# A change to a kernel

A Trainium2 kernel in raw Bass. Each change is traced through the code before it is run; then its result is given, and at the end why.

## The inputs

From the reference program:

~~~python
kernel_name = 'mk_xattn_ffn_d2_seqx_r4_e822e7'
~~~

The reference program's inputs, by name, type and shape:

~~~text
x: float32 [16, 512, 256]
ctx_1024: float32 [16, 64, 256]
mask_SxS2_bk0: bool [512, 64]
mask_BxS2_bk1: bool [16, 64]
L0_xattn_Wq: float32 [256, 256]
L0_xattn_bq: float32 [256]
L0_xattn_Wk: float32 [256, 256]
L0_xattn_bk: float32 [256]
L0_xattn_Wv: float32 [256, 256]
L0_xattn_bv: float32 [256]
L0_xattn_Wo: float32 [256, 256]
L0_xattn_bo: float32 [256]
L0_ffn_Wr: float32 [256, 8]
L0_ffn_br: float32 [8]
L0_ffn_W_up: float32 [4, 256, 682]
L0_ffn_b_up: float32 [4, 682]
L0_ffn_W_down: float32 [8, 682, 256]
L0_ffn_b_down: float32 [8, 256]
L1_xattn_wq: float32 [256, 256]
L1_xattn_bq: float32 [256]
L1_xattn_wk: float32 [256, 256]
L1_xattn_bk: float32 [256]
L1_xattn_wv: float32 [256, 256]
L1_xattn_bv: float32 [256]
L1_xattn_wo: float32 [256, 256]
L1_xattn_bo: float32 [256]
L1_ffn_Wg: float32 [8, 256, 256]
L1_ffn_Wu: float32 [8, 256, 256]
L1_ffn_Wd: float32 [8, 256, 256]
L1_ffn_Wr: float32 [256, 8]
L1_ffn_temperature: float32 [1]
~~~

## The kernel

This version passes the check below. Parts that the changes do not touch are left out, as marked.

~~~python
import math
from contextlib import ExitStack
import numpy as np
import concourse.bass as bass
from concourse import mybir
F32 = mybir.dt.float32
F32R = mybir.dt.float32r
BF16 = mybir.dt.bfloat16
F16 = mybir.dt.float16
I32 = mybir.dt.int32
U8 = mybir.dt.uint8
ALU = mybir.AluOpType
# ... lines 13 to 15 left out
B, S, D = 16, 512, 256
SK = 64
H, DH = 16, 16
KC = D // P
TT = S // P
HH = H // KC
NP = H // 2
NT = B * TT
VW = DH + 1
# ... lines 25 to 29 left out
ROWS = 2 * DH
# ... lines 31 to 37 left out
def after(eng, sem, value):
    if not isinstance(value, int) or value > 0:
        eng.wait_ge(sem, value)
class Semaphores:
# ... lines 42 to 46 left out
    def clear(self, pool):
        for sem in self.taken:
# ... lines 49 to 56 left out
    def sem(self, name):
        return self.const["sems"].take(f"{self.phase}_{name}")
# ... lines 59 to 71 left out
def layernorm_stats(dve, xs, parts, stats, mv, rstd, tmp, sem, start, passed, before=()):
# ... lines 73 to 86 left out
    cols = slice(parts[0] * TT, (parts[-1] + 1) * TT)
# ... lines 88 to 107 left out
def unread(pe, out, ident16, n):
    for k in range(n):
        pe.matmul(out, ident16[:, :], ident16[:, :].unsqueeze(1).to_broadcast([P, 4, P]), start=True, stop=True)
# ... lines 111 to 114 left out
def constant_parts(sc, const):
# ... lines 116 to 119 left out
    keyf = sc.sb("keysel_f", [P, 2, SK])
# ... lines 121 to 125 left out
    def selectors(pool):
# ... lines 127 to 130 left out
        pool.affine_select(out=headmask[:, :], in_=headmask[:, :], compare_op=ALU.is_ge, fill=0.0, base=0,
                           pattern=[[-DH, HH]], channel_multiplier=1).then_inc(made, 1)
        pool.affine_select(out=keyf[:, :, :], in_=keyf[:, :, :], compare_op=ALU.not_equal, fill=1.0, base=0,
                           pattern=[[0, 2], [-1, SK]], channel_multiplier=1).then_inc(made, 1)
        v = negf[:, :, :].rearrange("p c (a k) -> p (c a) k", a=2)
        for j in range(PAIR_ROWS):
            pool.affine_select(out=v, in_=v, compare_op=ALU.not_equal, fill=-1.0, base=-ROWS * j,
                               pattern=[[-1, 2 * KC], [0, SK]], channel_multiplier=1).then_inc(made, 1)
            pool.wait_ge(made, 6 + j)
        pool.affine_select(out=keyf[:, :, :], in_=keyf[:, :, :], compare_op=ALU.not_equal, fill=1.0, base=-SK,
                           pattern=[[0, 2], [-1, SK]], channel_multiplier=1).then_inc(made, 1)
        pool.affine_select(out=headmask[:, :], in_=headmask[:, :], compare_op=ALU.is_ge, fill=0.0, base=DH - 1,
                           pattern=[[DH, HH]], channel_multiplier=-1).then_inc(made, 1)
# ... lines 144 to 150 left out
    return dict(identity=identity, selectors=selectors, ident_made=ident_made, made=made, made_all=12 + PAIR_ROWS)
def alloc_shared(nc, ctx):
    sc = Scope(nc, ctx, "shared")
    shared = {"ctxT": sc.sb("ctxT", [P, KC, B, 2, SK], side="right")}
    for n in ("wk", "wv", "wq", "wo"):
        shared[n] = sc.sb(n, [P, KC, D], side="right")
    shared["bv"] = sc.sb("bv_bcast", [P, D], side="right")
    shared["bias"] = sc.sb("bias", [P, E], side="right")
# ... lines 159 to 161 left out
    shared["same_e"] = sc.sb("same_e", [P, E, CHUNKS], F16, side="right")
    shared["cand"] = sc.sb("cand", [P, 1], I32, side="right")
    return shared
def setup_parts(sc, const, kv, w, psum, v_bank, V_BANKS, shared, layer):
    BH = B // 2
    ctxT, wk, wv, bv, wq, wo = (shared[n] for n in ("ctxT", "wk", "wv", "bv", "wq", "wo"))
    ctx_in = sc.sb("ctx_in", [P, B * SK // P, D]) if layer == 0 else None
    ctx_loaded, wk_loaded, wv_loaded = sc.sem("ctx_loaded"), sc.sem("wk_loaded"), sc.sem("wv_loaded")
    qo_loaded = sc.sem("qo_loaded")
    small_loaded = sc.sem("small_loaded")
# ... lines 172 to 177 stand in the diff
    if w["mask"] is not None:
        mask32, pad32 = sc.sb("mask_u8", [P, S // 4], I32), sc.sb("pad_u8", [P, B // 4], I32)
        rows32, pads32 = sc.sb("rows_u8", [P, TT, SK // 4], I32), sc.sb("pads_u8", [P, B, SK // 4], I32)
    SMALL = (5 if layer == 0 else 4) * 16
    def load(sp, first_rows=None, more_rows=None):
        if layer == 0:
            sp.dma_start(ctx_in[:, :, :], w["ctx"].rearrange("(n p) d -> p n d", p=P)).then_inc(ctx_loaded, 16)
            first_rows()
            sp.dma_start(wk[:, :, :], w["wk"].rearrange("(c p) d -> p c d", p=P)).then_inc(wk_loaded, 16)
            more_rows()
            sp.dma_start(wv[:, :, :], w["wv"].rearrange("(c p) d -> p c d", p=P)).then_inc(wv_loaded, 16)
            sp.dma_start(bv[:, :], w["bv"].partition_broadcast(P)).then_inc(small_loaded, 16)
# ... lines 190 to 197 left out
        if w["mask"] is not None:
            for a in range(2):
                sp.dma_start(mask32[a * SK:(a + 1) * SK, :], w["mask"]).then_inc(mask_loaded, 16)
                sp.dma_start(pad32[a * SK:(a + 1) * SK, :], w["pad"]).then_inc(mask_loaded, 16)
# ... lines 202 to 205 left out
    def clear(pool):
        pool.memset(kv["wr"][:, :, :], 0.0).then_inc(wr_cleared, 1)
        pool.memset(kv["v"][:, :, :, :], 0.0).then_inc(v_cleared, 1)
        pool.wait_ge(v_cleared, 1)
        pool.memset(kv["v"][:, :, :, DH:DH + 1], 1.0).then_inc(v_cleared, 1)
        pool.wait_ge(v_cleared, 2)
    def turn_context(pe):
# ... lines 213 to 219 left out
    def keys(pe, i):
# ... lines 221 to 228 left out
    def values(pe, b):
# ... lines 230 to 232 left out
        if v_bank >= 4 and b < V_BANKS:
            pe.wait_ge(k_out, v_bank - 4 + b + 1)
        if b >= V_BANKS:
            pe.wait_ge(v_out, 2 * (b - V_BANKS + 1))
        for c in range(KC):
            v = pe.matmul(psum[:, v_bank + b % V_BANKS, 0:D], ctxT[:, c, b, :, :], wv[:, c, :], start=(c == 0), stop=(c == KC - 1))
        v.then_inc(v_made, 1)
    def context_out(act):
        for n in range(2 * KC):
            act.wait_ge(turned, n + 1)
            act.activation(ctxT[:, n // 2, (n % 2) * BH:(n % 2 + 1) * BH, 0, :],
                           psum[:, n, :].rearrange("p (b k) -> p b k", k=SK), ACT.Copy).then_inc(turned_out, 1)
    def high_parts(act):
        act.wait_ge(small_loaded, SMALL)
        for m in range(KC):
            for n in range(2):
                act.wait_ge(k_made, 2 * m + n + 1)
                act.activation(kv["kT_hi"][:, m, n * 512:(n + 1) * 512], psum[:, 4 + 2 * m + n, :], ACT.Identity,
                               bias=kv["bk"][:, m:m + 1]).then_inc(k_hi, 1)
        if layer == 0:
            act.wait_ge(qo_loaded, 32)
        act.activation(kv["wq_hi"][:, :, :], wq[:, :, :], ACT.Copy).then_inc(split_hi, 1)
        act.activation(kv["wo_hi"][:, :, :], wo[:, :, :], ACT.Copy).then_inc(split_hi, 1)
    def context_twice(dve):
        for n in range(2 * KC):
            dve.wait_ge(turned_out, n + 1)
            dve.tensor_copy(ctxT[:, n // 2, (n % 2) * BH:(n % 2 + 1) * BH, 1, :],
                            psum[:, n, :].rearrange("p (b k) -> p b k", k=SK)).then_inc(turned_twice, 1)
    def keys_out(dve, i):
# ... lines 262 to 264 left out
        m, cols = i // 2, slice(i % 2 * 512, (i % 2 + 1) * 512)
        dve.scalar_tensor_tensor(kv["kT_lo"][:, m, cols], psum[:, 4 + i, :], kv["bk"][:, m:m + 1],
                                 kv["kT_hi"][:, m, cols].bitcast(F32), ALU.add, ALU.subtract).then_inc(k_out, 1)
    def query_rest(dve):
# ... lines 269 to 271 left out
        dve.tensor_tensor(kv["wq_lo"][:, :, :], wq[:, :, :], kv["wq_hi"][:, :, :].bitcast(F32), ALU.subtract).then_inc(split_lo, 1)
    def output_rest(dve):
        dve.tensor_tensor(kv["wo_lo"][:, :, :], wo[:, :, :], kv["wo_hi"][:, :, :].bitcast(F32), ALU.subtract).then_inc(split_lo, 1)
# ... lines 275 to 278 left out
        dve.tensor_scalar(kv["mask_rows"][:, :, :], rows32[:, :, :].bitcast(U8), BIG, -BIG, ALU.mult, ALU.add)
        dve.tensor_copy(kv["mask"][:, :], mask32[:, :].bitcast(U8))
    def key_pads(dve):
        dve.tensor_scalar(kv["pad"][:, :], pad32[:, :].bitcast(U8), BIG, None, ALU.mult)
    def values_out(dve, b):
        if b == 0:
            dve.wait_ge(v_cleared, 2)
        dve.wait_ge(v_made, b + 1)
        for a in range(2):
            rows = slice(a * SK, (a + 1) * SK)
# ... lines 289 to 295 stand in the diff
def router_scores(sc, const, logits, psum, shared, br, w_next):
    names = ("bias", "top", "total", "score", "by_e", "turned", "same_e", "cand")
    bias, top, total, score, by_e, turned, same_e, cand = (shared[n] for n in names)
    bias_loaded, next_loaded = sc.sem("bias_loaded"), sc.sem("next_loaded")
    step, centred, exps = sc.sem("score_step"), sc.sem("centred"), sc.sem("score_exps")
    all_by_e, by_e_turned, groups_made = sc.sem("all_by_e"), sc.sem("by_e_turned"), sc.sem("groups_made")
    PARTS = (slice(0, (B - 3) * TT), slice((B - 3) * TT, NT))
    def load_bias(sp):
        sp.dma_start(bias[:, :], br.partition_broadcast(P)).then_inc(bias_loaded, 16)
    def load_next(sp, v_out, split_lo):
        sp.wait_ge(v_out, 2 * B)
        sp.wait_ge(split_lo, 2)
        for n in ("wk", "wv", "wq", "wo"):
            sp.dma_start(shared[n][:, :, :], w_next[n].rearrange("(c p) d -> p c d", p=P)).then_inc(next_loaded, 16)
        sp.dma_start(shared["bv"][:, :], w_next["bv"].partition_broadcast(P)).then_inc(next_loaded, 16)
# ... lines 311 to 329 left out
    def stages(dve):
# ... lines 331 to 336 left out
        def over_e(x):
            return x.unsqueeze(2).to_broadcast([P, x.shape[1], E])
        def centre(part):
# ... lines 340 to 343 left out
            then(dve.tensor_tensor(x, logits[:, tiles, :], bias[:, :].unsqueeze(1).to_broadcast([P, t.shape[1], E]), ALU.add))
# ... lines 345 to 362 left out
    return dict(load_bias=load_bias, load_next=load_next, all_loaded=all_loaded, same_expert=same_expert, exp=exp, turn=turn, stages=stages)
def attention(nc, const, kv, psum, src, dst, dst_normed, dst_turned, logits_all, setup_of=None, scores_of=None, opening_of=None):
    masked = kv["masked"]
    ident = const["ident"]
    with ExitStack() as ctx:
        sc = Scope(nc, ctx, kv["name"], const)
        x_in = sc.sb("x_in", [P, 2, TT, D])
        x_bias = sc.sb("x_bias", [P, 2, TT, D])
        x_new = sc.sb("x_new", [P, 2, TT, D])
        normed = sc.sb("normed", [P, TT, D])
        normed_new = sc.sb("normed_new", [P, 2, TT, D])
# ... lines 374 to 376 left out
        kb_hi, kb_lo = sc.sb("kb_hi", [P, 2, KC, 2, SK], F32R), sc.sb("kb_lo", [P, 2, KC, 2, SK], F32R)
        v_cur = sc.sb("v_cur", [P, 2, NP, SLOT])
        s_max = sc.sb("s_max", [P, TT, PAIR_ROWS, ROWS])
        maxT = sc.sb("maxT", [P, S], F32R)
        probs = sc.sb("probs", [P, NP, S])
# ... lines 382 to 391 left out
        mask_tok = sc.sb("mask_tok", [P, 2, TT, SK], BF16) if masked else None
# ... lines 393 to 416 left out
        setup = setup_of(sc) if setup_of else None
# ... lines 418 to 441 left out
        def _(sp):
            def load(b, p, half):
# ... lines 444 to 460 left out
            def body(b, p, half):
# ... lines 462 to 468 left out
                if there(b + 3):
                    load(b + 3, 1 - p, half + 1 + p)
# ... lines 471 to 481 left out
            if setup:
                setup["load"](sp, lambda: load(0, 0, 0), lambda: load(1, 1, 0))
            else:
                for b in range(2):
                    load(b, b, 0)
            load(2, 0, 1)
            if scored:
                scored["load_bias"](sp)
                scored["load_next"](sp, setup["v_out"], setup["split_lo"])
# ... lines 491 to 497 left out
        def _(pool):
            if setup:
                setup["identity"](pool)
                setup["clear"](pool)
# ... lines 502 to 509 left out
            def roots(b):
# ... lines 511 to 517 left out
                cols = slice(0 if ahead else TT, 2 * TT if new else TT)
# ... lines 519 to 527 left out
            def input_side(b, p, half):
# ... lines 529 to 540 left out
                after(pool, st_made, done(NP, b - 1, 0))
                own = const["evenodd"][:, :].unsqueeze(1).unsqueeze(3).to_broadcast([P, KC, 2, SK])
                for out, k in ((kb_hi, kv["kT_hi"]), (kb_lo, kv["kT_lo"])):
                    cols = k[:, :, bass.ds(b * SK, SK)].bitcast(F32).unsqueeze(2).to_broadcast([P, KC, 2, SK])
                    pool.tensor_tensor(out[:, p, :, :, :], cols, own, ALU.mult).then_inc(kb_ready, 1)
            def input_bias(b, p, half):
# ... lines 547 to 549 left out
                bo = kv["bo"][:, :].unsqueeze(1).to_broadcast([P, TT, D])
# ... lines 551 to 563 left out
            if setup:
                pool.wait_ge(setup["v_out"], 2 * B)
# ... lines 566 to 568 left out
        def _(pe):
# ... lines 570 to 576 left out
            def queries(b, p):
                pe.wait_ge(turned_lo, b + 1)
                for m in range(KC):
                    for c in range(KC):
                        cols = slice(m * P, (m + 1) * P)
# ... lines 582 to 584 left out
            def masks(p):
                for j in range(PAIR_ROWS):
                    pe.matmul(psum[:, 2 + j, :], const["ident16"][:, :],
                              mask_tok[:, p, :, :].unsqueeze(2).to_broadcast([P, TT, 2, SK]), start=True, stop=False)
            def maxima(b, p, c):
                pe.wait_ge(q_hi, done(KC, b, c + 1))
                if c == 0:
                    pe.wait_ge(kb_ready, done(2, b, 2))
                    after(pe, max_ready, b)
                    after(pe, exp_done, done(NP, b - 1, NP))
# ... lines 595 to 600 left out
                for t in range(TT):
                    for j in range(PAIR_ROWS):
                        rows = slice(j * ROWS, (j + 1) * ROWS)
                        m = pe.matmul(psum[:, 2 + j, t * P:(t + 1) * P], qT_hi[rows, p, c, t * P:(t + 1) * P],
                                      kb_hi[rows, p, c, :, :], start=not masked, stop=not masked or t == TT - 1)
# ... lines 606 to 614 left out
            def scores(b, p, c):
                if c == 0:
                    pe.wait_ge(q_lo, done(KC, b, KC))
                else:
                    pe.wait_ge(exp_done, done(NP, b, c * PAIR_ROWS))
                quarters = [(psum[:, 2 + j, :], slice(j * ROWS, (j + 1) * ROWS)) for j in range(PAIR_ROWS)]
                for out, rows in quarters:
                    pe.matmul(out, kb_hi[rows, p, c, :, :], qT_hi[rows, p, c, :], start=True, stop=False)
                for out, rows in quarters:
                    pe.matmul(out, kb_hi[rows, p, c, :, :], qT_lo[rows, p, c, :], start=False, stop=False)
                for out, rows in quarters:
                    pe.matmul(out, kb_lo[rows, p, c, :, :], qT_hi[rows, p, c, :], start=False, stop=False)
                if c == 0:
                    pe.wait_ge(max_ready, b + 1)
                for out, rows in quarters:
                    m = pe.matmul(out, const["negsel"][rows, c, :], maxT[rows, :], start=False, stop=not masked)
                    if not masked:
                        m.then_inc(st_made, 1)
                if masked:
                    for j, (out, rows) in enumerate(quarters):
                        keys = slice(j % 2 * SK, (j % 2 + 1) * SK)
                        pe.matmul(out, const["keysel"][keys, :, :], mask_cur[keys, p, :], start=False, stop=True).then_inc(st_made, 1)
            def weighted_values(b, p, r):
                pe.wait_ge(exp_done, done(NP, b, (r + 1) * PAIR_ROWS))
# ... lines 639 to 644 left out
                for a in range(2):
                    keys = slice(a * SK, (a + 1) * SK)
                    for q in range(PAIR_ROWS):
                        j = r * PAIR_ROWS + q
                        m = pe.matmul(psum[q * SLOT:(q + 1) * SLOT, 6 + a, :], v_cur[keys, p, j, :], probs[keys, j, :], start=True, stop=True)
                m.then_inc(av_made, 1)
            def turn_values(b, r):
                if r == 0:
                    pe.wait_ge(av_copied, done(2 * KC, b, 2 * KC))
                elif there(b + 1):
# ... lines 655 to 667 left out
            def outputs(b):
                pe.wait_ge(a_lo, done(KC, b, KC))
                for t in range(TT):
                    if t == 0:
                        after(pe, lg_out, b - 1)
                    for c in range(KC):
                        rows = slice(t * P, (t + 1) * P)
                        m = three_passes(pe, psum[:, 6 + t // 2, (t % 2) * D:(t % 2 + 1) * D], aT_hi[:, c, rows], aT_lo[:, c, rows],
# ... lines 676 to 748 left out
            def set_up_and_first():
                pe.wait_ge(setup["ident_made"], 2)
                setup["turn_context"](pe)
                for i in range(2 * KC):
                    setup["keys"](pe, i)
                pe.wait_ge(setup["turned_twice"], KC)
                turn_input(0, 0)
                for b in range(0, 4):
                    setup["values"](pe, b)
                pe.wait_ge(setup["split_lo"], 1)
                queries(0, 0)
                for b in range(4, 8):
                    setup["values"](pe, b)
                maxima(0, 0, 0)
                for b in range(8, 12):
                    setup["values"](pe, b)
                maxima(0, 0, 1)
                for b in range(12, B):
                    setup["values"](pe, b)
                pe.wait_ge(cleared, 1)
                pe.wait_ge(setup["v_out"], 2 * B)
                turn_maxima(0)
                pe.wait_ge(setup["made"], setup["made_all"])
                pe.wait_ge(setup["split_lo"], 2)
# ... lines 773 to 790 left out
        def _(act):
            def input_hi(b, p):
                act.wait_ge(turned, b + 1)
                after(act, q_made, done(KC, b, 0))
                act.activation(nT_hi[:, :, :], psum[:, 0:KC, :], ACT.Copy).then_inc(turned_hi, 1)
            def queries_hi(b, p, m):
                act.wait_ge(q_made, done(KC, b, m + 1))
                act.activation(qT_hi[:, p, m, :], psum[:, m, :], ACT.Identity, bias=kv["bq"][:, m:m + 1]).then_inc(q_hi, 1)
            def exps(b, pairs):
                if 0 in pairs:
                    after(act, av_made, done(KC, b, 0))
                for j in pairs:
                    act.wait_ge(st_made, done(NP, b, j + 1))
                    act.activation(probs[:, j, :], psum[:, 2 + j % PAIR_ROWS, :], ACT.Exp, scale=DH ** -0.5).then_inc(exp_done, 1)
            def values_copy(b, r):
                act.wait_ge(av_made, done(KC, b, r + 1))
                after(act, a_turned, b)
                after(act, lg_turned, b - 2)
                for a in range(2):
                    act.activation(av_raw[:, r, a, :], psum[:, 6 + a, :], ACT.Copy).then_inc(av_copied, 1)
            def maxima_copy(b):
                act.wait_ge(max_turned, b + 1)
                after(act, st_made, done(NP, b, 0))
                act.activation(maxT[:, :], psum[:, 7, :], ACT.Copy).then_inc(max_ready, 1)
            def new_copy(b, p, half, bank):
# ... lines 816 to 819 left out
                act.activation(newT[:, p, :, :], psum[:, bank:bank + KC, :], ACT.Copy).then_inc(new_out, 1)
            def input_norm(b, p):
                act.wait_ge(shifted, b)
                after(act, turned, b)
                for t in range(TT):
                    act.activation(normed[:, t, :], x_in[:, p, t, :], ACT.Identity, bias=shift[:, t:t + 1],
                                   scale=rstd[:, t:t + 1]).then_inc(norm_in, 1)
            def new_norm(b, p, half):
# ... lines 828 to 831 left out
                for t in range(TT):
                    act.activation(normed_new[:, p, t, :], x_new[:, p, t, :], ACT.Identity, bias=shift[:, TT + t:TT + t + 1],
                                   scale=rstd[:, TT + t:TT + t + 1]).then_inc(norm_out, 1)
            def logits_rows(b, bank):
                act.wait_ge(lg_made, b + 1)
                after(act, lg_turned, b)
                act.activation(by_row[:, :], psum[:, bank, 0:P], ACT.Copy).then_inc(lg_copied, 1)
            def attention_hi(b):
                act.wait_ge(a_turned, b + 1)
                after(act, o_made, done(KC, b, 0))
                for c in range(KC):
                    act.activation(aT_hi[:, c, :], psum[:, c, :], ACT.Copy).then_inc(a_hi, 1)
            def body(b, p, half):
# ... lines 845 to 857 left out
                values_copy(b, 0)
                if there(b + 1):
                    queries_hi(b + 1, 1 - p, 1)
                values_copy(b, 1)
# ... lines 862 to 884 left out
            if setup:
                setup["context_out"](act)
# ... lines 887 to 894 left out
        def _(dve):
            def mask_of(b, p):
                after(dve, st_made, done(NP, b - 1, 0))
                dve.tensor_scalar(mask_cur[:, p, :], kv["mask"][:, :], kv["pad"][:, bass.ds(b, 1)], -BIG,
                                  ALU.mult, ALU.add).then_inc(mask_ready, 1)
                pads = kv["pad_rows"][:, bass.ds(b, 1), :].to_broadcast([P, TT, SK])
# ... lines 901 to 920 left out
            def second_shift(col):
                cols = slice(col, col + TT)
# ... lines 923 to 930 left out
            def maxima(b, c, half):
# ... lines 932 to 935 left out
                s = psum[:, 2:2 + PAIR_ROWS, half * 2 * P:(half + 1) * 2 * P].rearrange("p j (t a k) -> p t j a k", a=2, k=SK)
                dve.tensor_reduce(s_max[:, 2 * half:2 * half + 2, :, 2 * c:2 * c + 2], s, AX.X, ALU.max).then_inc(s_taken, 1)
            def normalise(b, r):
# ... lines 939 to 942 left out
                dve.reciprocal(recip[:, r, :], av[:, :, DH]).then_inc(av_recip, 1)
                dve.wait_ge(av_recip, done(KC, b, r + 1))
                dve.tensor_tensor(att[:, r, :, :].rearrange("p t (n c) -> p (t n) c", c=DH), av[:, :, 0:DH],
                                  recip[:, r, :].unsqueeze(2).to_broadcast([P, NT // 2, DH]), ALU.mult).then_inc(av_taken, 1)
            def router_copy(b, bank):
                dve.wait_ge(lg_turned, b + 1)
                rows = psum[:, bank, P:2 * P].rearrange("p (t e) -> p t e", e=SLOT)[:, :, 0:E]
                dve.tensor_copy(logits_all[:, bass.ds(b * TT, TT), :], rows).then_inc(lg_out, 1)
# ... lines 951 to 957 left out
            def residual(b, p, half):
# ... lines 959 to 961 left out
                for n in range(KC):
                    dve.wait_ge(o_made, done(KC, b, n + 1))
                    tiles = slice(2 * n, 2 * n + 2)
                    dve.tensor_tensor(x_new[:, p, tiles, :], psum[:, 6 + n, :].rearrange("p (t d) -> p t d", d=D),
                                      x_bias[:, p, tiles, :], ALU.add).then_inc(x_ready, 1)
            def body(b, p, half):
# ... lines 968 to 988 left out
                for r in range(KC):
# ... lines 990 to 995 left out
                    elif ends:
# ... lines 997 to 1001 left out
                elif scored:
# ... lines 1003 to 1010 left out
            def last_copies(p):
                if dst_turned is not None:
                    dve.wait_ge(kept[p], 16 * (B // 2 - 1))
                for t in range(TT):
                    dve.wait_ge(tile_turned, t + 1)
                    rows = slice(t * P, (t + 1) * P)
                    dve.tensor_copy(newT[:, p, :, rows], psum[:, 4 + t % 2, 0:KC * P].rearrange("p (c s) -> p c s", c=KC)).then_inc(tile_out, 1)
# ... lines 1018 to 1046 left out
            if setup:
# ... lines 1048 to 1050 left out
                setup["query_rest"](dve)
                setup["output_rest"](dve)
            input_lo(0)
            if setup:
                for b in range(0, 4):
                    setup["values_out"](dve, b)
# ... lines 1057 to 1064 left out
            for c in range(KC):
                if setup:
                    for b in range(4 + 4 * c, 8 + 4 * c):
                        setup["values_out"](dve, b)
                for half in range(2):
                    maxima(0, c, half)
            if setup:
                for b in range(12, B):
                    setup["values_out"](dve, b)
            batches(dve, body, close)
def alloc_layer(sc, masked):
    kv = {"masked": masked, "name": sc.phase}
    for n in ("kT_hi", "kT_lo"):
        kv[n] = sc.sb(n, [P, KC, B * SK], F32R)
    for n in ("wq_hi", "wq_lo", "wo_hi", "wo_lo"):
        kv[n] = sc.sb(n, [P, KC, D], F32R)
    kv["v"] = sc.sb("v_aug", [P, B, NP, SLOT])
    kv["bo"] = sc.sb("bo_bcast", [P, D])
    kv["bk"], kv["bq"] = sc.sb("bk_col", [P, KC]), sc.sb("bq_col", [P, KC])
    kv["wr"] = sc.sb("wr_sb", [P, KC, SLOT])
    if masked:
        kv["mask"], kv["pad"] = sc.sb("mask_keep", [P, S], BF16), sc.sb("pad_keep", [P, B])
        kv["mask_rows"], kv["pad_rows"] = sc.sb("mask_rows", [P, TT, SK], BF16), sc.sb("pad_rows", [P, B, SK], BF16)
# ... lines 1088 to 1091 left out
HALF_E = E // 2
PER_LANE = TOPK // P
SETUP_LAG = 2
SLOT = 32
F = 682
GROUPS_UP = 4
FC = -(-F // P)
FR = F - (FC - 1) * P
ROW = D + E
# ... lines 1101 to 1120 left out
def route_expert_choice(nc, const, psum, shared, rows_dram, idx, signs, setup_of, past):
    with ExitStack() as ctx:
        sc = Scope(nc, ctx, "choice", const)
# ... lines 1124 to 1128 left out
        before, ones = sc.sb("before", [P, P], BF16), sc.sb("ones", [P, P], BF16)
# ... lines 1130 to 1147 left out
        setup = setup_of(sc)
        SETUP_ITEMS = 2 * KC + B
# ... lines 1150 to 1160 left out
        CHUNK_TILES = [(g, slice(t, t + CHUNK)) for g in range(2) for t in range(0, NT, CHUNK)]
        block = ctx.enter_context(nc.Block(no_gpsimd_drain=True))
        @block.sync
        def _(sp):
            setup["load"](sp)
            sp.dma_start(rows_dram.rearrange("(t p) r -> p t r", p=P)[:, :, D:ROW], score[:, :, :]).then_inc(scores_stored, 16)
            sp.wait_ge(scores_stored, 16)
        @block.gpsimd
        def _(pool):
            setup["clear"](pool)
# ... lines 1171 to 1174 left out
            pool.iota(high_no[:, :, :], pattern=[[1, SLOT], [0, HALF_E]], base=1, channel_multiplier=0, allow_small_or_imprecise_dtypes=True).then_inc(made, 1)
            pool.iota(lane_no[:, :], pattern=[[0, 1]], base=0, channel_multiplier=1, allow_small_or_imprecise_dtypes=True).then_inc(made, 1)
            pool.wait_ge(made, 6)
            pool.memset(keep_on[:, :, 0:1], 0.0).then_inc(made, 1)
            pool.affine_select(out=before[:, :], in_=before[:, :], compare_op=ALU.is_gt, fill=0.0, base=0,
                               pattern=[[1, P]], channel_multiplier=-1).then_inc(made, 1)
            for q in range(P // SLOT):
                pool.wait_ge(made, 8 + q)
                pool.iota(pos_no[q * SLOT:(q + 1) * SLOT, :, :], pattern=[[1, PER_LANE], [0, NT]], base=q * PER_LANE, channel_multiplier=SLOT,
                          allow_small_or_imprecise_dtypes=True).then_inc(made, 1)
# ... lines 1185 to 1193 stand in the diff
                act.wait_ge(low_made, n + 1)
                own = coded[:, g, tiles, :, :]
                act.activation(own, own, ACT.Copy, scale=lane_no[:, 0:1]).then_inc(lane_made, 1)
        @block.tensor
        def _(pe):
            for i in range(TOP_BIT + 1):
                pe.wait_ge(hit, i + 1)
                pe.matmul(psum[:, 1, 0:1], same_e[:, :, :], count[:, :], start=True, stop=True).then_inc(counted, 1)
                if i < 2 * KC:
                    setup["keys"](pe, i)
                elif i < SETUP_ITEMS:
                    setup["values"](pe, i - 2 * KC)
# ... lines 1206 to 1208 left out
            pe.wait_ge(setup["v_out"], 2 * B)
# ... lines 1210 to 1229 left out
        def _(dve):
            n = 0
            def then(instruction):
                nonlocal n
                instruction.then_inc(step, 1)
                n += 1
                dve.wait_ge(step, n)
            def over_t(x):
                return x.unsqueeze(2).to_broadcast([P, E, NT])
            for i in range(TOP_BIT + 1):
                dve.tensor_scalar(hits[:, :], turned[:, :, :].rearrange("p r q -> p (r q)"), cand[:, :].bitcast(F32), 0.0,
                                  ALU.is_ge, ALU.add, accum_out=count[:, :]).then_inc(hit, 1)
# ... lines 1242 to 1258 stand in the diff
                tried = 1 << (TOP_BIT - i)
                dve.tensor_scalar(drop[:, :], psum[:, 1, 0:1], float(TOPK), float(tried), ALU.is_lt, ALU.mult).then_inc(decided, 1)
                dve.wait_ge(decided, i * 2 + 1)
                dve.scalar_tensor_tensor(cand[:, :], cand[:, :], tried >> 1, drop[:, :], ALU.bitwise_or, ALU.bitwise_xor).then_inc(decided, 1)
                dve.wait_ge(decided, i * 2 + 2)
            dve.tensor_copy(limits[:, :], cand[:, :].bitcast(F32).to_broadcast([P, P])).then_inc(found_all, 1)
            dve.wait_ge(limits_turned, 1)
            then(dve.tensor_copy(thresh[:, :], psum[:, 1, 0:P]))
            dve.wait_ge(made, 8)
# ... lines 1268 to 1292 left out
            for g in range(2):
                own = slice(g * HALF_E, (g + 1) * HALF_E)
                dve.scalar_tensor_tensor(high[:, g, :, :].rearrange("p t i -> p i t"), part[:, own, :], 1.0, chosen[:, own, :],
# ... lines 1296 to 1300 left out
            for g, tiles in CHUNK_TILES:
                for out, x, no, made_sem in ((coded, low, low_no, low_made), (one_high, high, high_no, high_made)):
                    dve.tensor_tensor(out[:, g, tiles, :, :], x[:, g, tiles, :].unsqueeze(2).to_broadcast([P, CHUNK, SLOT, HALF_E]),
                                      no[:, :, :].unsqueeze(1).to_broadcast([P, CHUNK, SLOT, HALF_E]), ALU.is_equal).then_inc(made_sem, 1)
            dve.wait_ge(ends_made, 1)
            dve.wait_ge(made, 12)
            then(dve.tensor_tensor(passed_ends[:, :, :, :], ends[:, :, :].unsqueeze(2).to_broadcast([P, E, PER_LANE, NT]),
                                   pos_no[:, :, :].unsqueeze(1).to_broadcast([P, E, PER_LANE, NT]), ALU.is_le))
# ... lines 1309 to 1313 left out
            own = own_expert[:, :].unsqueeze(1).unsqueeze(1).to_broadcast([P, 2, SLOT, HALF_E])
            dve.tensor_tensor(lane_all[:, :, :, :], psum[:, 1:3, 0:P].rearrange("p g (s i) -> p g s i", i=HALF_E), own, ALU.mult).then_inc(own_made, 1)
# ... lines 1316 to 1325 left out
HT = HALF // P
GJ = 2 * EP
PAIRS = FC // 2
def expert_choice_mixture(nc, const, psum, idx, signs, x, x_normed, w_up, b_up, w_down):
    with ExitStack() as ctx:
        sc = Scope(nc, ctx, "moe", const)
        rows = sc.sb("rows", [P, GJ, HT, ROW])
        gates = sc.sb("gates", [P, GJ, HT])
        idx_get, idx_add = sc.sb("idx_get", [P, EP, 2 * HT], I32), sc.sb("idx_add", [P, EP, 2 * HT], I32)
        wu, wd = sc.sb("wu", [P, KC, FP]), sc.sb("wd", [P, FC, D])
        wu_hi, wu_lo = sc.sb("wu_hi", [P, KC, FP], F32R), sc.sb("wu_lo", [P, KC, FP], F32R)
        wd_hi, wd_lo = sc.sb("wd_hi", [P, EP, FC, D], F32R), sc.sb("wd_lo", [P, EP, FC - 1, D], F32R)
# ... lines 1338 to 1342 left out
        y = sc.sb("y", [P, 2, HT, D])
# ... lines 1344 to 1375 left out
        def _(pool):
            def pass_wait():
                pool.sem_inc(passed, 1)
            def gather(e, i, h):
# ... lines 1380 to 1389 left out
                for t in range(HT):
                    at = bass.IndirectOffsetOnAxis(ap=idx_get[:, i, h * HT + t:h * HT + t + 1], axis=0)
                    pool.indirect_dma_start(rows[:, i * 2 + h, t, :], None, x_normed, at, compute_op=ALU.bypass).then_inc(rows_in[i * 2 + h], 16)
# ... lines 1393 to 1418 left out
        def _(pe):
            def turn(g, j, q):
                pe.wait_ge(rows_in[j], q * (16 * HT) + 16 * HT)
                after(pe, xT_ready, g)
                for c in range(KC):
                    for t in range(HT):
                        m = pe.transpose(psum[:, c, t * P:(t + 1) * P], rows[:, j, t, c * P:(c + 1) * P], const["ident"][:, :])
                m.then_inc(turned, 1)
            def up(g, j, turn_next):
                p = j % 2
                pe.wait_ge(xT_ready, g + 1)
                for f in range(FC):
# ... lines 1431 to 1436 left out
                    cols = slice(f * P, (f + 1) * P)
# ... lines 1438 to 1441 left out
            def down(g, j):
                p, i = j % 2, j // 2
                pe.wait_ge(lo_made, done(PAIRS + 1, g, PAIRS + 1))
                for t in range(HT):
                    if t % 2 == 0:
                        pe.wait_ge(y_made, g * HT - (2 if t == 0 and j else 0))
                    rows_t = slice(t * P, (t + 1) * P)
                    out_t = psum[:, 6 + t // 2, (t % 2) * D:(t % 2 + 1) * D]
# ... lines 1450 to 1469 left out
        def _(act):
            def up_weights(q):
                act.wait_ge(wu_in, q * 32 + 32)
                act.activation(wu_hi[:, :, :], wu[:, :, :], ACT.Copy).then_inc(wu_hi_made, 1)
            def down_weights(e, i):
                act.wait_ge(wd_in, e * 16 + 16)
                for f in range(0, FC, 3):
                    act.activation(wd_hi[:, i, f:f + 3, :], wd[:, f:f + 3, :], ACT.Copy).then_inc(wd_hi_made, 1)
            def hidden(g, p, u):
                act.wait_ge(lo_made, g * (PAIRS + 1))
                for f in range(FC):
                    act.wait_ge(up_made, done(FC, g, f + 1))
                    act.activation(mid[:, f, :], psum[:, 2 + f % 4, :], ACT.Silu, bias=bu[:, f:f + 1]).then_inc(silu_made, 1)
                    if f % 2:
# ... lines 1484 to 1486 left out
                        if f < FC - 1:
                            act.activation(mid_hi[:, p, f - 1:f + 1, :], mid[:, f - 1:f + 1, :], ACT.Copy).then_inc(hi_made, 1)
                        else:
                            act.activation(mid_hi[:, p, f - 1, :], mid[:, f - 1, :], ACT.Copy).then_inc(hi_made, 1)
                            act.activation(mid_hi[0:PACKED, p, f, :], mid[0:PACKED, f, :], ACT.Copy, scale=sign[0:PACKED, 0:1]).then_inc(hi_made, 1)
# ... lines 1492 to 1504 left out
            for p in range(2):
                act.activation(mid_hi[96:P, p, FC - 1, :], sign[96:P, 0:1].to_broadcast([P - 96, HALF]), ACT.Copy).then_inc(cleared, 1)
# ... lines 1507 to 1509 left out
        def _(dve):
            def rows_lo(g, j, e, q):
                p = j % 2
                dve.wait_ge(rows_in[j], q * (16 * HT) + 16 * HT)
                dve.tensor_copy(gates[:, j, :], rows[:, j, :, bass.ds(e + D, 1)].rearrange("p t o -> p (t o)")).then_inc(gates_copied, 1)
# ... lines 1515 to 1529 left out
            def hidden_lo(g, p, u, rows_next):
                for k in range(PAIRS):
# ... lines 1532 to 1539 left out
                    else:
                        dve.wait_ge(hi_made, done(PAIRS + 1, g, PAIRS + 1))
                        f, own = FC - 1, mid_hi[0:FR, p, FC - 1, :]
                        dve.tensor_tensor(mid_lo[:, p, f - 1, :], mid[:, f - 1, :], mid_hi[:, p, f - 1, :].bitcast(F32), ALU.subtract).then_inc(lo_made, 1)
                        dve.tensor_tensor(own, own.bitcast(F32), mid[0:FR, f, :], ALU.subtract).then_inc(lo_made, 1)
            def outputs(g, p, j, u):
                dve.wait_ge(gates_copied, g + 1)
                dve.wait_ge(added[p], u * (16 * HT))
                for t in range(HT):
                    dve.wait_ge(down_made[p], done(HT, u, t // 2 * 2 + 2))
                    dve.tensor_scalar(y[:, p, t, :], psum[:, 6 + t // 2, (t % 2) * D:(t % 2 + 1) * D],
# ... lines 1551 to 1584 left out
def zone_buffers(sc, name, tiles, side=None):
# ... lines 1586 to 1588 left out
    sc = Scope(nc, ctx, "opened")
# ... lines 1590 to 1599 left out
def zone_router(sc, name, logits, temp, order, weight, tiles, bufs):
# ... lines 1601 to 1605 left out
    T = tiles.stop - tiles.start
# ... lines 1607 to 1614 left out
    def stages(dve):
# ... lines 1616 to 1619 left out
        def over_e(x):
            return x.unsqueeze(2).to_broadcast([P, T, E])
# ... lines 1622 to 1642 left out
        def largest(left):
            k, most, f = key[:, :, :], best[:, :], flag[:, :, :]
            keys = order[:, :].unsqueeze(1).to_broadcast([P, T, E])
            then(dve.tensor_reduce(most, left[:, :, :], AX.X, ALU.max))
            then(dve.tensor_tensor(k, left[:, :, :], over_e(most), ALU.is_ge))
            then(dve.tensor_tensor(k, k, keys, ALU.mult))
# ... lines 1649 to 1675 left out
    return dict(sigmoid_exp=sigmoid_exp, distance_exps=distance_exps, stages=stages)
def zone_opening(sc, logits, psum, opened, temperature, x_turned, w_gate, w_up, w_down):
    temp, order, raw = opened["temp"], opened["order"], opened["raw"]
    xn, xT_hi, xT_lo = opened["xn"], opened["xT_hi"], opened["xT_lo"]
    router = zone_router(sc, "first", logits, temp, order, opened["weight"], slice(0, TT), opened["first"])
# ... lines 1681 to 1690 left out
    def load(sp, n):
        src = (w_gate, w_up, w_down)[n % 3][n // 3, :, :].rearrange("(c p) f -> p c f", p=P)
        sp.dma_start(raw[:, n % 3, :].rearrange("p (c f) -> p c f", c=2), src).then_inc(raw_in[n % 3], 16)
    def load_first(sp):
        sp.dma_start(temp[:, :], temperature.partition_broadcast(P)).then_inc(temp_loaded, 16)
        for n in range(3):
            load(sp, n)
        sp.dma_start(xn[:, :, :], x_turned[0:1, :, :, :].rearrange("o c p s -> p (o c) s")).then_inc(xn_in, 16)
    def load_second(sp):
        sp.wait_ge(w_ready, 3)
        for n in range(3, 6):
            load(sp, n)
    def load_third(sp):
        sp.wait_ge(w_ready, 6)
        for n in range(6, 9):
            load(sp, n)
    def expert_order(pool):
        pool.iota(order[:, :], pattern=[[-1, E]], base=E, channel_multiplier=0, allow_small_or_imprecise_dtypes=True).then_inc(order_made, 1)
    def high_parts(act, matrices):
        for n in matrices:
            act.wait_ge(raw_in[n % 3], n // 3 * 16 + 16)
            act.activation(part(n, "hi"), raw[:, n % 3, :], ACT.Copy).then_inc(w_hi, 1)
# ... lines 1713 to 1717 left out
    def rows_hi(act):
        act.wait_ge(xn_in, 16)
        act.activation(xT_hi[:, :, :], xn[:, :, :], ACT.Copy).then_inc(xT_hi_made, 1)
# ... lines 1721 to 1724 left out
    def gate_up(pe):
        pe.wait_ge(xT_ready, 1)
        for w, (name, bank, made) in enumerate((("wg", 0, gate_made), ("wu", 2, up_made))):
            pe.wait_ge(w_ready, w + 1)
            hi, lo = opened[f"{name}_hi"][0], opened[f"{name}_lo"][0]
            for i in range(IC):
                cols = slice(i * P, (i + 1) * P)
# ... lines 1732 to 1744 left out
    return dict(load_first=load_first, load_second=load_second, load_third=load_third, expert_order=expert_order,
# ... lines 1746 to 1748 left out
def zone_mixture(nc, const, psum, logits, opened, opening, x, x_turned, w_gate, w_up, w_down, out):
    RAW = 6
    with ExitStack() as ctx:
        sc = Scope(nc, ctx, "zmix", const)
        weight = opened["weight"]
        later = zone_router(sc, "rest", logits, opened["temp"], opened["order"], weight, slice(TT, NT), zone_buffers(sc, "rest", NT - TT))
        wg_hi, wg_lo, wu_hi, wu_lo, wd_hi, wd_lo = (opened[n] + [sc.sb(f"{n}{e}", [P, KC, I_FF], F32R) for e in range(OPEN_E, E)] for n in WEIGHT_PARTS)
        raw = sc.sb("raw", [P, RAW, 512])
        acc = sc.sb("acc", [P, 2, TT, D])
# ... lines 1758 to 1827 left out
        def _(pe):
            def gate_up(b, p, e, first):
# ... lines 1830 to 1832 left out
                for w, (hi, lo), bank, last_out, made in ((0, (wg_hi, wg_lo), 0, gate_out, gate_made), (1, (wu_hi, wu_lo), 2, up_out, up_made)):
# ... lines 1834 to 1836 left out
                    for i in range(IC):
                        cols = slice(i * P, (i + 1) * P)
# ... lines 1839 to 1842 left out
            def down(b, p, e, first):
# ... lines 1844 to 1847 left out
                for t in range(TT):
                    if t % 2 == 0:
                        after(pe, acc_made, n * TT - TT + t + 2)
                    rows = slice(t * P, (t + 1) * P)
                    for i in range(IC):
                        m = three_passes(pe, psum[:, 4 + t // 2, (t % 2) * D:(t % 2 + 1) * D], hid_hi[:, e % 2, i, rows],
                                         hid_lo[:, e % 2, i, rows], wd_hi[e][:, i, :], wd_lo[e][:, i, :], i == 0, i == IC - 1)
                    if t % 2:
                        m.then_inc(down_made, 1)
            def steps(r, last, first):
                for p in range(2):
                    b = r * 2 + p
                    for e in range(E):
                        if e < E - 1:
                            gate_up(b, p, e + 1, first and p == 0)
                        elif not (last and p == 1):
# ... lines 1864 to 1870 left out
        def _(act):
            def rows_hi(b, p, r):
# ... lines 1873 to 1875 left out
                act.activation(xT_hi[p][:, :, :], xn[p][:, :, :], ACT.Copy).then_inc(xT_hi_made, 1)
            def steps(r, last, first):
                for p in range(2):
                    b = r * 2 + p
                    for e in range(E):
# ... lines 1881 to 1891 left out
                        act.activation(hid_hi[:, e % 2, :, :], hid[:, :, :], ACT.Copy).then_inc(hi_made, 1)
# ... lines 1893 to 1900 left out
            def split_hi(n):
                slot, sem, count = loaded(n)
                act.wait_ge(sem, count)
                act.activation(parts(*matrices[n])[0], slot, ACT.Copy).then_inc(w_hi, 1)
# ... lines 1905 to 1909 left out
        def _(dve):
# ... lines 1911 to 1913 left out
            def add(b, p, e, r):
# ... lines 1915 to 1919 left out
                for t in range(TT):
                    if t % 2 == 0:
                        dve.wait_ge(down_made, n * 2 + t // 2 + 1)
                    dve.scalar_tensor_tensor(acc[:, p, t, :], psum[:, 4 + t // 2, (t % 2) * D:(t % 2 + 1) * D],
# ... lines 1924 to 1986 left out
        sc = Scope(nc, ctx, "main")
# ... lines 1988 to 1990 left out
        psum = ctx.enter_context(nc.psum_tensor("psum", [P, 8, 512], F32))
# ... lines 1992 to 2066 left out
~~~

## The check

Each version is built for the chip and then run in the instruction-level simulator with its race detector on. The run must end, and the outputs must be finite and agree with the reference within bounds. A version can fail by a data race, a semaphore race, a deadlock, NaN or inf, wrong values, a read of memory that it has not written, or a refusal by the build. The simulator fills memory that was never written with NaN and refuses most reads of bytes that still belong to an earlier tile.

## Change 1, to the kernel above

~~~diff
--- before.py
+++ after.py
@@ -172,6 +172,7 @@
     turned, turned_out, turned_twice = sc.sem("ctx_turned"), sc.sem("ctx_turned_out"), sc.sem("ctx_turned_twice")
     k_made, k_hi, k_out = sc.sem("k_made"), sc.sem("k_hi"), sc.sem("k_out")
     v_made, v_out = sc.sem("v_made"), sc.sem("v_out")
+    v_biased = sc.sem("v_biased")
     v_cleared, split_hi, split_lo = sc.sem("v_cleared"), sc.sem("split_hi"), sc.sem("split_lo")
     mask_loaded, wr_cleared = sc.sem("mask_loaded"), sc.sem("wr_cleared")
     NC8 = B * SK // P
@@ -289,7 +290,24 @@
             heads = psum[rows, v_bank + b % V_BANKS, 0:D].rearrange("p (j a c) -> p j a c", a=2, c=DH)[:, :, a, :]
             bias = bv[rows, :].rearrange("p (j a c) -> p j a c", a=2, c=DH)[:, :, a, :]
             dve.tensor_tensor(kv["v"][rows, b, :, 0:DH], heads, bias, ALU.add).then_inc(v_out, 1)
-    return dict(load=load, clear=clear, turn_context=turn_context, keys=keys, values=values, context_out=context_out,
+    def values_copy(act, b):
+        if b == 0:
+            act.wait_ge(v_cleared, 2)
+        act.wait_ge(v_made, b + 1)
+        for a in range(2):
+            rows = slice(a * SK, (a + 1) * SK)
+            heads = psum[rows, v_bank + b % V_BANKS, 0:D].rearrange("p (j a c) -> p j a c", a=2, c=DH)[:, :, a, :]
+            act.activation(kv["v"][rows, b, :, 0:DH], heads, ACT.Copy).then_inc(v_out, 1)
+    def values_bias(pool):
+        pool.wait_ge(v_out, 2 * B)
+        pool.wait_ge(split_lo, 2)
+        for a in range(2):
+            after(pool, v_biased, a)
+            rows = slice(a * SK, (a + 1) * SK)
+            bias = bv[rows, :].rearrange("p (j a c) -> p j a c", a=2, c=DH)[:, :, a, :]
+            own = kv["v"][rows, :, :, 0:DH]
+            pool.tensor_tensor(own, own, bias.unsqueeze(1).to_broadcast([SK, B, NP, DH]), ALU.add).then_inc(v_biased, 1)
+    return dict(load=load, clear=clear, values_copy=values_copy, values_bias=values_bias, turn_context=turn_context, keys=keys, values=values, context_out=context_out,
                            high_parts=high_parts, context_twice=context_twice, keys_out=keys_out, query_rest=query_rest, output_rest=output_rest, pad_masks=pad_masks,
                            key_masks=key_masks, key_pads=key_pads, values_out=values_out, turned_twice=turned_twice, v_out=v_out,
                            k_out=k_out, split_lo=split_lo, small_loaded=small_loaded)
@@ -1185,9 +1203,14 @@
             pool.wait_ge(made, 12)
             packing_signs(pool, *signs, signs_made)
             past.clear(pool)
+            setup["query_rest"](pool)
+            setup["output_rest"](pool)
+            setup["values_bias"](pool)
         @block.scalar
         def _(act):
             setup["high_parts"](act)
+            for b in range(B):
+                setup["values_copy"](act, b)
             act.wait_ge(run_made, 1)
             act.activation(ends[:, :, :], run[:, :, :], ACT.Copy).then_inc(ends_made, 1)
             for n, (g, tiles) in enumerate(CHUNK_TILES):
@@ -1242,17 +1265,11 @@
                 item = i - SETUP_LAG
                 if 0 <= item < 2 * KC:
                     setup["keys_out"](dve, item)
-                elif 0 <= item < SETUP_ITEMS:
-                    setup["values_out"](dve, item - 2 * KC)
-                elif item == SETUP_ITEMS:
-                    setup["query_rest"](dve)
-                elif item == SETUP_ITEMS + 1:
-                    setup["output_rest"](dve)
-                elif item == SETUP_ITEMS + 2:
+                elif item == 2 * KC + 0:
                     setup["pad_masks"](dve)
-                elif item == SETUP_ITEMS + 3:
+                elif item == 2 * KC + 1:
                     setup["key_masks"](dve)
-                elif item == SETUP_ITEMS + 4:
+                elif item == 2 * KC + 2:
                     setup["key_pads"](dve)
                     dve.tensor_reduce(own_expert[:, :], const["ident"][:, :].rearrange("p (s i) -> p i s", i=HALF_E), AX.X, ALU.add).then_inc(own_made, 1)
                 dve.wait_ge(counted, i + 1)
~~~

### Trace

1. The diff, hunk by hunk.
- Hunk 1 takes a new semaphore `v_biased` in `setup_parts`.
- Hunk 2 adds `values_copy` (ScalarE: PSUM bank `v_bank + b % V_BANKS` to `kv["v"]`, waits `v_cleared`, `v_made`, increments `v_out`) and `values_bias` (GpSimd: in-place add of `bv` onto `kv["v"][rows, :, :, 0:DH]`, waits `v_out`, `split_lo`, `v_biased`).
- Hunk 3, in `route_expert_choice`: the GpSimd queue gains `query_rest`, `output_rest`, `values_bias` after `past.clear(pool)`; the ScalarE queue gains 16 `values_copy` calls after `high_parts`.
- Hunk 4 removes `values_out`, `query_rest`, `output_rest` from the VectorE loop and moves `pad_masks`, `key_masks`, `key_pads` to items 4, 5, 6.

2. Constants. P = 128, KC = 2, NP = 8, SK = 64, DH = 16, SLOT = 32, B = 16, `SETUP_LAG = 2`. TensorE runs `keys` at i = 0..3 and `values` b = 0..15 at i = 4..19. The attention phase still calls `values_out`, `query_rest`, `output_rest` on VectorE, so only the choice phase changes.

3. Are the operands legal? `values_copy` reads PSUM rows 0:64 or 64:128 as [64, 8, 16] fp32 and writes `kv["v"][rows, b, :, 0:DH]`, also [64, 8, 16]; ScalarE may read PSUM. GpSimd cannot touch PSUM: `query_rest` and `output_rest` use `wq`, `wo`, `wq_hi`, `wo_hi`, `wq_lo`, `wo_lo`, and `values_bias` uses `kv["v"]` and `bv`, all from `sc.sb`. The bias operand is [64, 16, 8, 16] with steps 0, 32, 1, matching `own`; both inputs start at the same partition. `wq_lo` is F32R, and GpSimd writes F32R by the printed `pool.tensor_tensor(out[:, p, :, :, :], cols, own, ALU.mult)` into `kb_hi`. No illegal operand appears.

4. Does `v_out` still count as TensorE expects? Each `values_copy` adds 2, one per half. TensorE waits `2 * (b - V_BANKS + 1)` before reusing a bank: at b = V_BANKS it needs 2, both halves of batch 0; at b = 15 it needs 2·(16 − V_BANKS). ScalarE waits `v_made` ≥ 1 at b = 0, 9 at b = 8, 16 at b = 15. The total is 32, which meets `pe.wait_ge(setup["v_out"], 2 * B)` and the same wait in `values_bias`. In this phase ScalarE is the only engine that increments it, so the counts are unambiguous.

5. Can ScalarE's PSUM reads collide with VectorE's? `keys_out` reads banks 4..7. If `v_bank >= 4`, `pe.wait_ge(k_out, v_bank - 4 + b + 1)` puts the value matmul after `keys_out` of that bank, and ScalarE's read follows `v_made`; `keys_out` reads `kT_hi`, so it follows the `high_parts` read through its wait in lines 262 to 264 (left out). The counting matmul and `drop` use bank 1, written on every trip while values are open, so the value banks cannot include bank 1. The value of `v_bank` is not printed. Either way the new reads are chained behind `v_made`.

6. Is there a wait cycle in the loop? VectorE trip i gives `hit` i+1, runs `keys_out(i-2)` for i = 2..5, then waits `counted` i+1. TensorE at i = 4 runs `values(0)`, needing at most `k_out` ≥ 1 for v_bank = 4 (given at VectorE trip 2); at i = 5, `k_out` ≥ 2 (trip 3); the highest need, 4, is given in trip 5, which needs only `counted` ≥ 5 before it, issued ahead of `values(0)`. ScalarE's chain needs `k_made` 4 (TensorE i = 3), `v_cleared` 2 (GpSimd's first block), then `v_made`. The later `act.wait_ge(run_made, 1)` comes after all 16 copies, which depend on nothing that comes after the loop. No cycle forms.

7. `kv["v"]` writers. `clear` memsets it and sets column DH to 1, ending at `v_cleared` = 2; `values_copy` waits for that at b = 0. `values_bias` waits `v_out` ≥ 32, so all copies have landed. The halves a = 0 and a = 1 are disjoint partitions, and `after(pool, v_biased, a)` waits for 1 before the second. Column DH is outside `0:DH`, so the ones stay. The sum is psum + bias in fp32, one rounding, as before.

8. Who orders the read of `bv`? The removed `values_out` had no printed load wait. GpSimd waits `v_out` ≥ 32; those increments come from ScalarE after `act.wait_ge(small_loaded, SMALL)` in `high_parts`. For layer ≠ 0, `bv` is written by `load_next` in the earlier attention phase, which also returns `all_loaded`; its use is left out. The phase boundary and that chain stand ahead of the read.

9. The moved `query_rest` and `output_rest`. `high_parts` increments `split_hi` once for `wq_hi`, once for `wo_hi`. `output_rest` has no wait before its subtract of `wo_hi`, so it leans on lines 269 to 271 of `query_rest`, which are left out; those waits take the engine argument and travel to GpSimd in the same order. `split_lo` reaches 2 from GpSimd's own two instructions, and `pool.wait_ge(split_lo, 2)` is met. The two instructions write different tensors, so the warning in the Trainium skill, GPSIMD Engine Reference, that consecutive Pool instructions do not order the cores against each other, finds no shared bytes.

10. What goes with the removed VectorE blocks? `v_cleared` ≥ 2, `v_made` ≥ b+1 and the `query_rest` waits. `pad_masks` now runs at i = 6. Lines 275 to 278 and the rest of the mask waits are left out; the printed mask instructions read `rows32`, `mask32`, `pad32`, loaded under `mask_loaded`, which none of the removed waits name. `own_expert` is produced at i = 8 instead of 24 from `const["ident"]`, made in an earlier phase; `own_made` receives its increments in the same order. Whether `own_expert` shares bytes with a loop buffer cannot be seen (allocation left out).

11. `past.clear(pool)` precedes the new GpSimd waits. It clears the semaphores of the set `past`; `v_cleared`, `made`, `v_out` of this phase are in use around it by other engines, so they belong to the current set, and `v_biased` is taken through the same `sc.sem`. One extra semaphore per setup is a small growth; the total cannot be formed.

12. The end of the phase. The block is `nc.Block(no_gpsimd_drain=True)`, and the last GpSimd instruction is now the a = 1 add, whose `v_biased` = 2 nobody waits on. The next printed reader of `kv["v"]` is the following attention phase, which copies it into `v_cur` in left-out lines; `pool.wait_ge(setup["v_out"], 2 * B)` on the GpSimd queue, which the attention code has under `if setup:`, indicates that GpSimd is that reader. `clear` ends with `pool.wait_ge(v_cleared, 2)`, a wait on its own last write, while `values_bias` ends without one. The Trainium skill, VectorE: DVE Perf Modes, states that same-engine read-after-write needs a semaphore, and step 9's GpSimd warning says queue order is no barrier. No printed line orders the a = 1 add against the later read, or its unwaited `bv` read against reuse of that memory. `wq_lo`, `wo_lo` are covered by `split_lo` ≥ 2 and half a = 0 by `v_biased` ≥ 1. What the flag leaves undrained the Trainium skill does not say; `packing_signs` carries its own semaphore `signs_made`.

13. Weighing. Operands, counts, banks and values close; no deadlock is found. One access stays open: the final GpSimd write to `kv["v"][64:128]`, with an increment that no wait consumes, in a block declared without a GpSimd drain. The block-exit barrier may still order it, which would give a pass. The printed lines show no ordering, so a data race at the next phase's first read of `kv["v"]` is forecast as slightly more likely than a pass.

Verdict before the run: it fails with a data race (chance of passing: 45 in 100).

### Result

The version failed with a data race.

~~~text
RaceCondition: Serialization hazard (Pool instruction with Q7 core 0 reading SBUF partitions 64-79 then Pool instruction with Q7 core 4 reading SBUF partitions 64-79): the earlier instruction is Pool instruction #189 and engine Pool is only synchronized with Pool instructions through #188 when the current instruction issues; two Q7 cores both reading, or both writing, the same 16 SBUF partitions at the same time can corrupt data and hang the Pool engine (seen on trn2 hardware). Make the Pool engine wait for the earlier instruction's completion before it issues the current one.
Earlier instruction:
I-3666 :  PL TensorTensor wait:S[choice_v_biased]>=1 out=[dt.float32@att1_v_aug_set+262144:[[4096, 64], [32, 128], [1, 16]]] in=[dt.float32@att1_v_aug_set+262144:[[4096, 64], [32, 128], [1, 16]], dt.float32@shared_bv_bcast_set+16400:[[256, 64], [0, 16], [32, 8], [1, 16]]] op=AluOpType.add  update:S[choice_v_biased]++1
Current instruction:
I-4377 :  PL TensorCopy out=[dt.int32@moe_idx_get_set:[[16, 128], [1, 8]]] in=[dt.int32@lists_idx_set:[[64, 128], [1, 8]]]  update:S[moe_get_copied]++1
~~~

## Trying a fix

Step 12 found the open access: the a = 1 add, instruction #189, on `kv["v"]` partitions 64 to 127, whose second `v_biased` increment nobody waits on; Pool is synchronized only through #188. The current instruction is the `moe_idx_get_set` copy, where core 4 meets core 0 on partitions 64-79. A wait for 2 closing `values_bias` is needed.

~~~diff
--- before.py
+++ after.py
@@ -308,4 +308,5 @@
             own = kv["v"][rows, :, :, 0:DH]
             pool.tensor_tensor(own, own, bias.unsqueeze(1).to_broadcast([SK, B, NP, DH]), ALU.add).then_inc(v_biased, 1)
+        pool.wait_ge(v_biased, 2)
     return dict(load=load, clear=clear, values_copy=values_copy, values_bias=values_bias, turn_context=turn_context, keys=keys, values=values, context_out=context_out,
                            high_parts=high_parts, context_twice=context_twice, keys_out=keys_out, query_rest=query_rest, output_rest=output_rest, pad_masks=pad_masks,
~~~

The two adds raise `v_biased` to 2, so the new wait can be met and holds the GpSimd queue until instruction #189 has completed; the copy into `idx_get` and every later phase then follow it. It adds no semaphore and no memory, and no other engine has to act for it. What remains is a second fault that this race hid, such as operands of the moved work reused by a later phase; that seems less likely than a pass. Chance of passing: 83 in 100.

The patched version passed the check.

The run confirms that one wait for `v_biased` = 2 at the end of `values_bias` is enough for this check; the patched version was not run on a chip. It cures the fault and keeps the change whole. It gives up the overlap of the a = 1 add with the GpSimd work queued after it.

## Why change 1 failed

The deciding rule comes from the message: two Q7 cores must not both read, or both write, the same 16 partitions at once. The cores are counted from the start partition of the operand. The a = 1 add starts at partition 64, so core 0 serves partitions 64-79. The copy into `moe_idx_get_set` spans 128 partitions from partition 0, so core 4 serves 64-79. Nothing makes the copy wait for the add, so both cores can be at work there at once. The Trainium skill, GPSIMD Engine Reference, states that consecutive GpSimd instructions do not order the cores. Before the change, the GpSimd work ahead of `packing_signs` was waited on by `pool.wait_ge(v_cleared, 2)` and `pool.wait_ge(made, 12)`; the body of `packing_signs` is not printed. The message reports corruption and hangs on trn2 from this pattern; no chip run is shown.

The trace in hindsight. The unwaited instruction was right, the pair wrong. Step 12 decided it: nobody waits for `v_biased` = 2, and the block has no GpSimd drain. Step 13 placed the race "at the next phase's first read of `kv["v"]`"; the reported partner is an index copy of the mixture phase, which shares no tensor with the add. Step 12 guessed the reader of `kv["v"]`; steps 5, 8, 9 and 10 rested in part on left-out lines. Step 10's "at i = 8 instead of 24" miscounts: 24 is the old item, `SETUP_ITEMS + 4`, and with `SETUP_LAG = 2` it ran at i = 26; the verdict does not depend on it. Step 9 tested consecutive GpSimd instructions only for shared bytes, and this hazard needs none. Its pair is safe because both subtractions start at partition 0 and give each core the same partitions. The result settles that the block exit does not order the add before that later GpSimd copy. The wait in the patched version also covers the `bv` read that step 12 left open.

To carry over. When work moves onto GpSimd, compare the start partitions of its operands with those of the GpSimd instructions that can still be in flight beside it, even where they share no tensor. Where different cores would read, or would write, the same 16 partitions, GpSimd must wait for the earlier instruction's completion before it issues the later one. The later one may stand in another block: here the end of a block declared `no_gpsimd_drain=True` did not supply that wait.
